# A change to a kernel

A Trainium2 kernel in Tile. Each change is traced through the code before it is run; then its result is given, and at the end why.

## The inputs

From the reference program:

~~~python
kernel_name = 'mk_conv_attn_hybrid_d2_conv_nhwc256_362c03'
~~~

The reference program's inputs, by name, type and shape:

~~~text
x: float32 [1, 64, 64, 256]
L0_conv_W1: float32 [256, 256, 1, 1]
L0_conv_W3: float32 [256, 256, 3, 3]
L0_conv_W5: float32 [256, 256, 5, 5]
L0_conv_Wdw: float32 [768, 1, 3, 3]
L0_conv_Wproj: float32 [256, 256, 1, 1]
L0_conv_temperature: float32 [8, 1, 1]
L1_attn_in_proj_w: float32 [2, 1024, 256]
L1_attn_conv_w: float32 [2, 512, 4]
L1_attn_conv_b: float32 [2, 512]
L1_attn_x_proj_w: float32 [2, 48, 512]
L1_attn_dt_proj_w: float32 [2, 512, 16]
L1_attn_dt_proj_b: float32 [2, 512]
L1_attn_A_log: float32 [2, 512, 16]
L1_attn_Dp: float32 [2, 512]
L1_attn_out_proj_w: float32 [2, 256, 512]
L1_attn_ln_g: float32 [256]
L1_attn_ln_b: float32 [256]
L1_attn_w1: float32 [512, 256]
L1_attn_b1: float32 [512]
L1_attn_w2: float32 [256, 512]
L1_attn_b2: float32 [256]
L1_ffn_Wr: float32 [256, 8]
L1_ffn_br: float32 [8]
L1_ffn_W1: float32 [8, 256, 512]
L1_ffn_b1: float32 [8, 512]
L1_ffn_W2: float32 [8, 512, 256]
L1_ffn_b2: float32 [8, 256]
L1_ffn_gamma: float32 [256]
L1_ffn_beta: float32 [256]
~~~

## The kernel

This version passes the check below. Parts that the changes do not touch are left out, as marked.

~~~python
from contextlib import ExitStack
import concourse.bass as bass
import concourse.tile as tile
from concourse import mybir
from concourse._compat import with_exitstack
from concourse.masks import make_identity
FP = mybir.dt.float32
BF = mybir.dt.bfloat16
I32 = mybir.dt.int32
U32 = mybir.dt.uint32
AF = mybir.ActivationFunctionType
ALU = mybir.AluOpType
AX = mybir.AxisListType
PSUM = bass.MemoryType.PSUM
DRAM = bass.MemoryType.DRAM
P = 128
H = W = 64
NT = H * W
C = 256
CT = C // P
N = 512
NCH = NT // N
NB = NT // P
ROWS = N // W
# ... lines 25 to 28 left out
ET = DI // P
DS = 16
DR = 16
# ... lines 32 to 46 left out
def step(gen, n=1):
    for _ in range(n):
        if gen is None or next(gen, StopIteration) is StopIteration:
            return False
    return True
def drain(gen):
    while step(gen):
        pass
class Ctx:
    def __init__(self, tc, pool, rows, small, gmat):
# ... lines 57 to 63 left out
        self.ident = pool.tile([P, P], FP, name="ident")
# ... lines 65 to 76 left out
def layer_norm(cx, pool, new_psum, src, dst, mul=None, rest=0):
    nc = cx.nc
    ps = new_psum()
    for t in range(CT):
        nc.tensor.matmul(ps, cx.mean_mat, src[:, t, :], start=t == 0, stop=t == CT - 1)
    yield
    xc = pool.tile([P, CT, N], FP, name="ln_xc", tag="ln_xc", bufs=1)
    nc.vector.tensor_tensor(xc, src, ps[:, None, :].to_broadcast([P, CT, N]), ALU.subtract)
    yield
    nc.scalar.activation(dst, xc, AF.Square)
    yield
    ps = new_psum()
    for t in range(CT):
        nc.tensor.matmul(ps, cx.mean_mat, dst[:, t, :], start=t == 0, stop=t == CT - 1)
    yield
    rstd = pool.tile([P, N], FP, name="ln_rstd", tag="ln_rstd", bufs=1)
    nc.scalar.activation(rstd[0:1, :], ps[0:1, :], AF.Identity, bias=cx.eps[0:1, :])
    row = cx.rows.tile([1, N], FP, name="ln_row", tag="ln_row", bufs=2)
    nc.sync.dma_start(out=row, in_=rstd[0:1, :])
    few = pool.tile([P, N // P], FP, name="ln_few", tag="ln_few", bufs=1)
    nc.sync.dma_start(out=few, in_=row.rearrange("o (p j) -> (o p) j", p=P))
    for _ in range(1 + rest):
        yield
    nc.gpsimd.tensor_tensor(few, few, cx.minus_half, ALU.pow)
    inv = cx.rows.tile([1, N], FP, name="ln_inv", tag="ln_inv", bufs=2)
    nc.sync.dma_start(out=inv.rearrange("o (p j) -> (o p) j", p=P), in_=few)
    nc.sync.dma_start(out=rstd, in_=inv.to_broadcast([P, N]))
    for _ in range(1 + rest):
# ... lines 105 to 140 stand in the diff
        heads = one.tile([P, 32], FP, name="heads")
        pick = one.tile([P, P], FP, name="pick")
        nc.vector.tensor_reduce(
            pick.rearrange("p (a b) -> p a b", b=32)[:, :, 0:1], cx.ident.rearrange("p (a b) -> p a b", b=32),
            AX.X, ALU.add,
        )
        nc.vector.tensor_copy(
# ... lines 148 to 159 stand in the diff
        KS = {"k": 3, "v": 5}
# ... lines 161 to 185 stand in the diff
            if kind == "v":
                plus(y, w[1], w[3])
                plus(x, x, w[4])
# ... lines 189 to 194 stand in the diff
                if kind == "k":
                    madd(x, w_[2], 4.0, w_[0])
# ... lines 197 to 285 stand in the diff
                    if kind != "q":
                        if (kind, t) not in ready:
                            break
                        u = us[at["load"]] = up.tile([P, 5, C], FP, name="u", tag="u")
                        outer = {0: 0, PTS[kind][-1]: KS[kind] - 1}
                        nc.sync.dma_start(
                            out=u[:, 0 : KS[kind], :],
                            in_=RAW[kind][t, outer[i]] if i in outer else UD[kind][t][i - 1],
                        )
                    at["load"] += 1
                n = at["job"]
                (kind, half, t), i = jobs[n]
                if n - at["used"] >= depth or n >= at["load"] or (kind != "q" and (kind, half, i) not in V):
# ... lines 299 to 309 stand in the diff
                    for dy in range(k):
                        for ci in range(CT):
                            nc.tensor.matmul(
                                rows4(ps), u[:, dy, P * ci : P * ci + P], v[:, dy : dy + HR, ci, :],
                                start=dy + ci == 0, stop=dy == k - 1 and ci == CT - 1,
                            )
# ... lines 316 to 329 stand in the diff
                nc.scalar.copy(c, two)
                plus(a, rows4(one_), rows4(c))
                plus(b, rows4(one_), rows4(c), ALU.subtract)
            f = ((-0.25, -0.5, -1.0, -2.0),) if kind == "k" else (
# ... lines 334 to 515 stand in the diff
        qp = ctx.enter_context(tc.tile_pool(name="b_q", bufs=2))
        ep = ctx.enter_context(tc.tile_pool(name="b_e", bufs=10))
        sp = ctx.enter_context(tc.tile_pool(name="b_s", bufs=6))
        sm = ctx.enter_context(tc.tile_pool(name="b_sm", bufs=2))
        op = ctx.enter_context(tc.tile_pool(name="b_o", bufs=2))
        tl = ctx.enter_context(tc.tile_pool(name="b_tl", bufs=1))
        psc = ctx.enter_context(tc.tile_pool(name="b_psc", bufs=3, space=PSUM))
        pav = ctx.enter_context(tc.tile_pool(name="b_pav", bufs=1, space=PSUM))
        wpj = one.tile([P, CT, C], FP, name="wpj")
# ... lines 525 to 533 stand in the diff
        def load_q(c):
            q_t = qp.tile([P, CT, N], FP, name="q", tag="q")
            for t in range(CT):
                nc.sync.dma_start(out=q_t[:, t, :], in_=qd[t][:, N * c : N * c + N])
            return q_t
        def project(c, oT):
            xr = tl.tile([P, CT, N], FP, name="xr", tag="xr")
            nc.sync.dma_start(out=xr, in_=xT[:, N * c : N * c + N].rearrange("(t p) n -> p t n", p=P))
            yield
            ps = pair()
            for co in range(CT):
                for t in range(CT):
                    nc.tensor.matmul(
                        ps[:, co, :], wpj[:, t, P * co : P * co + P], oT[:, t, :],
# ... lines 548 to 551 left out
            nc.vector.tensor_tensor(x1, xr, ps, ALU.add)
            nc.sync.dma_start(out=x1d[c], in_=x1)
            yield
            u = tl.tile([P, CT, N], FP, name="u", tag="u")
            yield from layer_norm(cx, tl, lambda: pair()[:, 0, :], x1, u)
            nc.sync.dma_start(out=ud[c], in_=u)
            yield
        def add(xs, ys):
            out = []
            for x, y in zip(xs, ys):
                out.append(sp.tile([P, 2, N], FP, name="s", tag="s"))
                nc.vector.tensor_tensor(out[-1], x, y, ALU.add)
            return out
        def weigh(g, kb, es):
# ... lines 566 to 571 left out
            if kb == NB - 1:
                g.o = sm.tile([P, N], FP, name="o", tag="o")
                nc.scalar.copy(g.o, g.av)
        def sum_up(g, kb, ss):
# ... lines 576 to 579 left out
                    g.den[32 * h : 32 * h + 32, :], ones, ss[h // 2][:, h % 2, :],
                    start=kb == 3, stop=kb == NB - 1,
                )
            if kb == NB - 1:
                rs = sm.tile([P, N], FP, name="rs", tag="rs")
                nc.vector.reciprocal(rs, g.den)
                nc.vector.tensor_tensor(g.oT[:, g.t, :], g.o, rs, ALU.mult)
# ... lines 587 to 593 stand in the diff
                q_next = load_q(c + 1)
            oT = op.tile([P, CT, N], FP, name="oT", tag="oT")
            for t in range(CT):
                g, four = Group(t, oT), []
                for kb in range(NB):
                    ps = [pair(), pair()]
                    for h in range(4):
                        r = slice(32 * h, 32 * h + 32)
                        nc.tensor.matmul(
                            ps[h // 2][:, h % 2, :], kS[r, t, P * kb : P * kb + P], q_t[r, t, :],
# ... lines 604 to 606 left out
                    for i in range(2):
                        e = ep.tile([P, 2, N], FP, name="e", tag="e")
                        nc.scalar.activation(e, ps[i], AF.Exp)
                        es.append(e)
                    if last is not None:
                        weigh(*last)
                    if kb == 0:
                        g.av = pav.tile([P, N], FP, name="av", tag="av")
                    if due is not None and kb % 4 == 2:
                        sum_up(*due)
                        if kb == 2 and t == 0:
                            queue.append(project(c - 1, due[0].oT))
                    last = (g, kb, es)
                    four.append(es)
                    if len(four) == 2:
                        first = add(*four)
                    elif len(four) == 4:
                        second = add(*four[2:])
                        for x, y in zip(first, second):
                            nc.vector.tensor_tensor(x, x, y, ALU.add)
                        due, four = (g, kb, first), []
# ... lines 628 to 631 left out
        for task in queue + [project(NCH - 1, due[0].oT)]:
            drain(task)
def general_attention_phase(cx, xT, wproj, over, qs, qd, kd, vd, md, x1d, ud):
    nc, tc = cx.nc, cx.tc
    with tc.tile_pool(name="g_q", bufs=2) as pool:
# ... lines 637 to 641 left out
    with ExitStack() as ctx:
        one = ctx.enter_context(tc.tile_pool(name="g_one", bufs=1))
# ... lines 644 to 646 left out
        tl = ctx.enter_context(tc.tile_pool(name="g_tl", bufs=1))
        psc = ctx.enter_context(tc.tile_pool(name="g_psc", bufs=2, space=PSUM))
        pav = ctx.enter_context(tc.tile_pool(name="g_pav", bufs=2, space=PSUM))
        pmx = ctx.enter_context(tc.tile_pool(name="g_pmx", bufs=1, space=PSUM))
# ... lines 651 to 710 left out
        def project(c):
            xr = tl.tile([P, CT, N], FP, name="xr", tag="xr")
# ... lines 713 to 727 left out
            yield from layer_norm(cx, tl, lambda: pmx.tile([P, 2, N], FP, name="mx", tag="mx")[:, 0, :], x1, u)
# ... lines 729 to 740 left out
        drain(maxima(0))
        behind = None
        for p in range(4):
# ... lines 744 to 747 left out
            for c in range(NCH):
# ... lines 749 to 758 left out
                last = None
                for kb in range(NB):
# ... lines 761 to 769 left out
                    last = (kb, e)
# ... lines 771 to 779 left out
                if p == 3:
                    drain(behind)
                    behind = project(c)
            drain(behind)
def mamba_phase(cx, w_in, w_x, w_dt, w_out, w1, w2, x1d, ud, bcd, dtd, x2d, u2d, usum):
    nc, tc = cx.nc, cx.tc
    with ExitStack() as ctx:
        one = ctx.enter_context(tc.tile_pool(name="c_one", bufs=1))
        pr = ctx.enter_context(tc.tile_pool(name="c_pr", bufs=2))
        sp = ctx.enter_context(tc.tile_pool(name="c_sp", bufs=1))
# ... lines 790 to 793 left out
        tl = ctx.enter_context(tc.tile_pool(name="c_tl", bufs=1))
        pda = ctx.enter_context(tc.tile_pool(name="c_pda", bufs=2, space=PSUM))
        py = ctx.enter_context(tc.tile_pool(name="c_py", bufs=1, space=PSUM))
        pmm = ctx.enter_context(tc.tile_pool(name="c_pmm", bufs=2, space=PSUM))
        ptl = ctx.enter_context(tc.tile_pool(name="c_ptl", bufs=1, space=PSUM))
        win, wx, wout, aneg, halo, state, taps = [], [], [], [], [], [], []
        for d in range(2):
# ... lines 801 to 817 left out
            tp = one.tile([P, ET * 4, P], FP, name=f"taps{d}")
# ... lines 819 to 868 left out
        def prepare(i):
# ... lines 870 to 905 left out
            at = 0 if d else DR
# ... lines 907 to 947 left out
        def load_bc(i):
            tiles = []
# ... lines 950 to 957 left out
        def load_dt(i, e, j):
            tiles = []
# ... lines 960 to 1027 left out
        slots = [
            (i, e, k, j) for i in range(2 * NCH) for e in range(ET) for k in range(SQ) for j in (0, 2)
        ]
        SPS = ET * SQ * 2
        gots, bcs, dts, m_of, das, us, ys, hs = {}, {}, {}, {}, {}, {}, {}, {}
# ... lines 1033 to 1061 left out
        def sum_states(n):
            i, e, k, _ = slots[n]
# ... lines 1064 to 1081 left out
        with tc.manual_schedule(engines=ORDERED):
            load_u(0)
            drain(prepare(0))
# ... lines 1085 to 1091 left out
            for n, (i, e, k, j) in enumerate(slots):
                at = n % SPS
# ... lines 1094 to 1098 left out
                if nxt[0] < 2 * NCH:
                    if (k, j) == (SQ - 2, 0):
                        if e == ET - 1:
                            drain(prep)
# ... lines 1103 to 1122 left out
            drain(output(2 * NCH - 1))
            for t in tails:
                drain(t)
            drain(tail(NCH - 1))
def expert_phase(cx, experts, x2d, u2d, usum, outT):
    nc, tc = cx.nc, cx.tc
    with ExitStack() as ctx:
        one = ctx.enter_context(tc.tile_pool(name="d_one", bufs=1))
        io = ctx.enter_context(tc.tile_pool(name="d_io", bufs=3))
        hp = ctx.enter_context(tc.tile_pool(name="d_h", bufs=2))
        tl = ctx.enter_context(tc.tile_pool(name="d_tl", bufs=2))
        pmm = ctx.enter_context(tc.tile_pool(name="d_pmm", bufs=4, space=PSUM))
        po = ctx.enter_context(tc.tile_pool(name="d_po", bufs=2, space=PSUM))
        pln = ctx.enter_context(tc.tile_pool(name="d_pln", bufs=2, space=PSUM))
# ... lines 1137 to 1140 left out
        ps = pln.tile([P, N], FP, name="ln", tag="ln")
# ... lines 1142 to 1189 left out
        for k in range(2):
            row = one.tile([P, 1], U32, name=f"row{k}")
# ... lines 1192 to 1214 left out
        def finish(c, r, x):
            o = io.tile([P, CT, N], FP, name="o", tag="o")
            yield from layer_norm(cx, tl, lambda: pln.tile([P, N], FP, name="ln", tag="ln"), r, o)
# ... lines 1218 to 1225 left out
        for c in range(NCH):
# ... lines 1227 to 1249 left out
            drain(behind)
            behind = finish(c, r, x)
        drain(behind)
# ... lines 1253 to 1256 left out
):
    const = ctx.enter_context(tc.tile_pool(name="const", bufs=1))
    dram = ctx.enter_context(tc.tile_pool(name="dram", bufs=1, space=DRAM))
    nc = tc.nc
    cx = Ctx(tc, const, dram, small, gmat)
    usum = const.tile([P, CT, NCH], FP, name="usum")
    def scratch(n, shape, nm):
        return [dram.tile(shape, FP, name=f"{nm}{i}") for i in range(n)]
    qd = scratch(CT, [P, NT], "qd")
    kd = scratch(CT, [P, NT], "kd")
    qg = scratch(CT, [P, NT], "qg")
    md = scratch(4, [64, P], "md")
    x1d = scratch(NCH, [P, CT, N], "x1d")
    ud = scratch(NCH, [P, CT, N], "ud")
    bcd, dtd = scratch(2 * NCH, [2 * DS, N], "bcd"), scratch(4 * NCH, [ET, 32, 4, N], "dtd")
    x2d = scratch(NCH, [P, CT, N], "x2d")
    u2d = scratch(NCH, [P, CT, N], "u2d")
    vd = scratch(CT, [P, NB, P], "vd")
    uk = [scratch(4, [P, 3, C], f"uk{co}") for co in range(CT)]
    uv = [scratch(6, [P, 5, C], f"uv{co}") for co in range(CT)]
    x1g, ug, x2g, u2g, bcg, dtg = (
        scratch(NCH, [P, CT, N], "x1g"), scratch(NCH, [P, CT, N], "ug"), scratch(NCH, [P, CT, N], "x2g"),
        scratch(NCH, [P, CT, N], "u2g"), scratch(2 * NCH, [2 * DS, N], "bcg"),
        scratch(4 * NCH, [ET, 32, 4, N], "dtg"),
    )
    temp = const.tile([P, CT], FP, name="temp")
    nc.vector.tensor_scalar(temp, cx.col("temp", 0, CT), SAFE, -SAFE, ALU.min, ALU.max)
    over = const.tile([P, CT], FP, name="over")
    nc.vector.tensor_scalar(over, cx.col("temp", 0, CT), -1.0, None, ALU.mult)
    nc.vector.tensor_tensor(over, over, cx.col("temp", 0, CT), ALU.max)
    nc.vector.tensor_scalar(over, over, 1.0 / SAFE, 1.0, ALU.mult, ALU.max)
    hot = const.tile([P, NE], FP, name="hot")
    nc.vector.tensor_scalar(hot, cx.col("heads", 0, NE), -1.0, None, ALU.mult)
    nc.vector.tensor_tensor(hot, hot, cx.col("heads", 0, NE), ALU.max)
    hottest = const.tile([P, 1], FP, name="hottest")
# ... lines 1292 to 1301 stand in the diff
        general_attention_phase(cx, xT, wproj, over, qd, qg, kd, vd, md, x1g, ug)
        mamba_phase(cx, w_in, w_x, w_dt, w_out, w_m1, w_m2, x1g, ug, bcg, dtg, x2g, u2g, usum)
        expert_phase(cx, experts, x2g, u2g, usum, outT)
def _layout(i):
    import numpy as np
    def chan(a):
        a = a.reshape(-1, P, *a.shape[1:])
# ... lines 1309 to 1315 left out
    def conv_w(w):
        k = w.shape[-1]
        return w.reshape(CT, P, CT, P, k, k).transpose(0, 5, 3, 4, 2, 1).reshape(CT, k, P, k, C)
# ... lines 1319 to 1323 left out
    fields = {
        "wdw": chan(i["L0_conv_Wdw"].reshape(3 * C, 9)),
        "temp": chan(np.repeat(i["L0_conv_temperature"].reshape(-1), 32)),
        "lng": chan(i[a + "ln_g"]), "lnb": chan(i[a + "ln_b"]), "b1": chan(i[a + "b1"]), "b2": chan(i[a + "b2"]),
        "wr": chan(i[f + "Wr"]), "gamma": chan(i[f + "gamma"]), "beta": chan(i[f + "beta"]),
        "br": np.repeat(i[f + "br"][None, :], P, axis=0),
        "heads": np.repeat(i["L0_conv_temperature"].reshape(1, -1), P, axis=0),
# ... lines 1331 to 1375 left out
~~~

## The check

Each version is built for the chip and then run in the instruction-level simulator with its race detector on. The run must end, and the outputs must be finite and agree with the reference within bounds. A version can fail by a data race, a semaphore race, a deadlock, NaN or inf, wrong values, a read of memory that it has not written, or a refusal by the build. The simulator fills memory that was never written with NaN and refuses most reads of bytes that still belong to an earlier tile. Tile gives a tile its slot at its first write; tiles of one tag take their slots in the order in which the code first writes them, while other ready work may be reordered; a deadlock over slots is found when the kernel is built.

## Change 1, to the kernel above

~~~diff
--- before.py
+++ after.py
@@ -105,36 +105,36 @@
         yield
     (mul or nc.vector).tensor_tensor(dst, xc, rstd[:, None, :].to_broadcast([P, CT, N]), ALU.mult)
     yield
-def conv_phase(cx, xT, w1, w3, w5, temp, qd, kd, vd, uk, uv, kS):
+def conv_phase(cx, xT, w1, w3, w5, temp, qd, kd, vd, uk, uv):
     nc, tc = cx.nc, cx.tc
     HR = 32
     LAG = 24
     TX = W // 4
     with ExitStack() as ctx:
         one = ctx.enter_context(tc.tile_pool(name="a_one", bufs=1))
-        vp = ctx.enter_context(tc.tile_pool(name="a_v", bufs=1))
         up = ctx.enter_context(tc.tile_pool(name="a_u", bufs=3))
+        rp = ctx.enter_context(tc.tile_pool(name="a_r", bufs=1))
         tp = ctx.enter_context(tc.tile_pool(name="a_t", bufs=6))
-        accp = ctx.enter_context(tc.tile_pool(name="a_acc", bufs=2))
-        pcv = ctx.enter_context(tc.tile_pool(name="a_pcv", bufs=5, space=PSUM))
-        pms = ctx.enter_context(tc.tile_pool(name="a_pms", bufs=3, space=PSUM))
-        xs = [kS[:, t, :].rearrange("p (h w) -> p h w", w=W) for t in range(CT)]
+        accp = ctx.enter_context(tc.tile_pool(name="a_acc", bufs=3))
+        pcv = ctx.enter_context(tc.tile_pool(name="a_pcv", bufs=4, space=PSUM))
+        pms = ctx.enter_context(tc.tile_pool(name="a_pms", bufs=1, space=PSUM))
+        place = [one.tile([P, 36 * CT * TX], FP, name=f"v{i}") for i in range(9)]
         for t in range(CT):
-            for half in range(2):
+            for b in range(4):
                 nc.sync.dma_start(
-                    out=kS[:, t, 2048 * half : 2048 * half + 2048],
-                    in_=xT[P * t : P * t + P, 2048 * half : 2048 * half + 2048],
-                )
-        xpad = one.tile([P, H + 4, CT, W + 4], FP, name="xpad")
+                    out=place[4 * t + b][:, 0 : 16 * W], in_=xT[P * t : P * t + P, 16 * W * b : 16 * W * (b + 1)]
+                )
+        xpad = one.tile([P, H + 4, CT, 4, TX + 1], FP, name="xpad")
         nc.gpsimd.memset(xpad[:, 0:2], 0.0)
         nc.gpsimd.memset(xpad[:, H + 2 : H + 4], 0.0)
-        nc.gpsimd.memset(xpad[:, 2 : H + 2, :, 0:2], 0.0)
-        nc.gpsimd.memset(xpad[:, 2 : H + 2, :, W + 2 : W + 4], 0.0)
-        pad = one.tile([P, HR + 10, W + 2], FP, name="pad")
-        nc.gpsimd.memset(pad[:, :, 0], 0.0)
-        nc.gpsimd.memset(pad[:, :, W + 1], 0.0)
-        nc.gpsimd.memset(pad[:, HR + 9, :], 0.0)
-        edges = {k: one.tile([P, 9, W], FP, name=f"edge{i}") for i, k in enumerate((0, 1, "q"))}
+        nc.gpsimd.memset(xpad[:, 2 : H + 2, :, 0:2, 0], 0.0)
+        nc.gpsimd.memset(xpad[:, 2 : H + 2, :, 2:4, TX], 0.0)
+        pads = [one.tile([P, HR + 10, 6, TX], FP, name=f"pad{i}") for i in range(2)]
+        for pad in pads:
+            nc.gpsimd.memset(pad[:, :, 0, 0], 0.0)
+            nc.gpsimd.memset(pad[:, :, 5, TX - 1], 0.0)
+        edges = {k: one.tile([P, 9, 6, TX], FP, name=f"edge{i}") for i, k in enumerate((0, 1, "q"))}
+        out_t = one.tile([P, 4 * N], FP, name="out_t")
         wq = one.tile([P, CT, C], FP, name="wq")
         for t in range(CT):
             nc.sync.dma_start(out=wq[:, t, :], in_=w1[t, 0, :, 0, :])
@@ -148,12 +148,29 @@
             heads.rearrange("p (a b) -> p a b", b=8),
             pick.rearrange("p (a b) -> p a b", b=32)[:, :, 0:1].to_broadcast([P, 4, 8]),
         )
+        first_of = one.tile([P, 32], FP, name="first_of")
+        nc.vector.memset(first_of, 0.0)
+        for h in range(4):
+            nc.vector.memset(first_of[:, 8 * h : 8 * h + 1], 1.0)
         rep = one.tile([P, 4], FP, name="rep")
         for h in range(4):
             nc.vector.tensor_reduce(
                 rep[:, h : h + 1], cx.ident.rearrange("p (j a) -> p a j", a=32)[:, 8 * h, :], AX.X, ALU.add
             )
         nc.vector.tensor_copy(pick.rearrange("p (a b) -> p a b", b=32), rep[:, :, None].to_broadcast([P, 4, 32]))
+        pick_q = []
+        for t in range(CT):
+            x = tp.tile([P, 4, 32], FP, name="px", tag="t")
+            nc.vector.tensor_scalar(
+                x, heads[:, None, :].to_broadcast([P, 4, 32]), temp[:, t : t + 1], None, ALU.mult
+            )
+            y = one.tile([P, 4, 32], FP, name=f"px{t}")
+            nc.vector.tensor_tensor(y, x, first_of[:, None, :].to_broadcast([P, 4, 32]), ALU.mult)
+            ps = pms.tile([P, N], FP, name="ps", tag=f"ps{t}")
+            nc.tensor.transpose(ps[:, 0:P], y.rearrange("p a b -> p (a b)"), cx.ident)
+            pq = one.tile([P, P], FP, name=f"pick_q{t}")
+            nc.vector.tensor_copy(pq, ps[:, 0:P])
+            pick_q.append(pq)
         wdw = one.tile([P, 54], FP, name="wdw_s")
         for kind, f in ((0, 1.0), (1, -1.0 / 6.0), (2, -2.0 / 9.0)):
             nc.vector.tensor_scalar(wdw[:, 18 * kind : 18 * kind + 18], cx.col("wdw", 18 * kind, 18), f, None, ALU.mult)
@@ -161,25 +178,23 @@
         PTS = {"k": (1, 2, 3, 4, 0, 5), "v": (1, 2, 3, 4, 5, 6, 0, 7)}
         RAW = {"k": w3, "v": w5}
         UD = {"k": uk, "v": uv}
-        def scratch():
-            return vp.tile([P, CT * 36 * TX * 2], FP, name="w", tag="w")
         def madd(out, x, f, y):
             nc.vector.scalar_tensor_tensor(out, x, f, y, ALU.mult, ALU.add)
         def plus(out, x, y, op=ALU.add):
             nc.vector.tensor_tensor(out, x, y, op)
-        def load_raw(kind, co, dy, tag):
+        def load_raw(kind, co, dy, pool=rp, tag="wr"):
             n = KS[kind]
-            r = vp.tile([P, 5, C], FP, name="wr", tag=tag)
-            nc.sync.dma_start(out=r[:, 0:n, :], in_=RAW[kind][co, :, :, dy, :].rearrange("x p c -> p x c"))
+            r = pool.tile([P, 5, C], FP, name="wr", tag=tag)
+            nc.gpsimd.dma_start(out=r[:, 0:n, :], in_=RAW[kind][co, :, :, dy, :].rearrange("x p c -> p x c"))
             return r
         def weights(kind, co, dy, r):
-            s = scratch()
-            x, y = s[:, 0:C], s[:, C : 2 * C]
+            s = tp.tile([P, 2, C], FP, name="wx", tag="t")
+            x, y = s[:, 0, :], s[:, 1, :]
             w = [r[:, i, :] for i in range(KS[kind])]
             def pair(i):
                 o = tp.tile([P, 2, C], FP, name="wo", tag="t")
                 return o, lambda: [
-                    nc.sync.dma_start(out=UD[kind][co][i + v - 1][:, dy, :], in_=o[:, v, :]) for v in range(2)
+                    nc.gpsimd.dma_start(out=UD[kind][co][i + v - 1][:, dy, :], in_=o[:, v, :]) for v in range(2)
                 ]
             o, store = pair(1)
             plus(x, w[0], w[2])
@@ -189,6 +204,7 @@
             plus(o[:, 0, :], x, y if kind == "v" else w[1])
             plus(o[:, 1, :], x, y if kind == "v" else w[1], ALU.subtract)
             store()
+            yield
             for i in (3, 5) if kind == "v" else (3,):
                 o, store = pair(i)
                 w_ = w if i == 3 else w[::-1]
@@ -197,89 +213,103 @@
                     odd = w_[1]
                 else:
                     madd(x, w_[4], 4.0, w_[2])
-                    madd(y, w_[3] if i == 3 else w_[3], 4.0, w_[1])
+                    madd(y, w_[3], 4.0, w_[1])
                     madd(x, x, 4.0, w_[0])
                     odd = y
                 madd(o[:, 0, :], odd, 2.0, x)
                 madd(o[:, 1, :], odd, -2.0, x)
                 store()
-        V = {}
-        def tiles(kind, half, *pts):
-            n = HR + KS[kind] - 1
-            out = []
-            for i in pts:
-                v = V[kind, half, i] = vp.tile([P, 36, CT, TX], FP, name=f"v{i}", tag=f"v{i}")
-                out.append(v[:, 0:n].rearrange("p r t j -> p (r t) j"))
-            return out
+                yield
+        V, free = {}, list(range(9))
         def inputs(kind, half):
             n = HR + KS[kind] - 1
             o = 3 - KS[kind] // 2 - 1
-            xr = xpad[:, HR * half + o : HR * half + o + n].rearrange("p r t w -> p (r t) w")
-            d = [xr[:, :, o + i : o + i + 4 * TX - 3 : 4] for i in range(8 if kind == "v" else 6)]
-            def temps():
-                s = scratch().rearrange("p (e n) -> p e n", e=2)[:, :, 0 : CT * n * TX]
-                return [s[:, e, :].rearrange("p (r j) -> p r j", j=TX) for e in range(2)]
-            e, f = temps()
-            a, b = tiles(kind, half, 1, 2)
+            xr = xpad[:, HR * half + o : HR * half + o + n].rearrange("p r t s e -> p (r t) s e")
+            d = []
+            for i in range(8 if kind == "v" else 6):
+                c = i if kind == "v" else i + 1
+                d.append(xr[:, :, c % 4, c // 4 : c // 4 + TX])
+            def at_place(i):
+                return place[i][:, 0 : n * CT * TX].rearrange("p (r j) -> p r j", j=TX)
+            def stand(i, s):
+                V[kind, half, i] = place[s].rearrange("p (r t j) -> p r t j", t=CT, j=TX)
+                where[kind, half, i] = s
+            for a in range(1, 7 if kind == "v" else 5, 2):
+                while len(free) < 3:
+                    yield False
+                pe, pf, pa = free[:3]
+                del free[:3]
+                e, f, x = at_place(pe), at_place(pf), at_place(pa)
+                if a == 1 and kind == "v":
+                    plus(e, d[2], d[6])
+                    plus(f, d[1], d[5])
+                    yield True
+                    madd(e, d[4], -4.25, e)
+                    madd(f, d[3], -4.25, f)
+                elif a == 1:
+                    madd(e, d[2], -4.0, d[4])
+                    madd(f, d[1], -4.0, d[3])
+                elif a == 3 and kind == "v":
+                    madd(e, d[6], 4.0, d[2])
+                    madd(f, d[5], 4.0, d[1])
+                    yield True
+                    madd(e, d[4], -5.0, e)
+                    madd(f, d[3], -5.0, f)
+                elif a == 3:
+                    plus(e, d[4], d[2], ALU.subtract)
+                    plus(f, d[3], d[1], ALU.subtract)
+                else:
+                    madd(e, d[2], 4.0, d[6])
+                    madd(f, d[1], 4.0, d[5])
+                    yield True
+                    madd(e, d[4], -5.0, e)
+                    madd(f, d[3], -5.0, f)
+                yield True
+                if a == 1:
+                    plus(x, e, f)
+                    plus(f, e, f, ALU.subtract)
+                elif a == 3:
+                    madd(x, f, 2.0, e)
+                    madd(f, f, -2.0, e)
+                else:
+                    madd(x, e, 2.0, f)
+                    nc.vector.scalar_tensor_tensor(f, e, 2.0, f, ALU.mult, ALU.subtract)
+                free.append(pe)
+                stand(a, pa)
+                stand(a + 1, pf)
+                yield True
+            while len(free) < 2:
+                yield False
+            pe, pf = free[:2]
+            del free[:2]
+            e, f = at_place(pe), at_place(pf)
             if kind == "v":
-                plus(e, d[2], d[6])
-                plus(f, d[1], d[5])
-                madd(e, d[4], -4.25, e)
-                madd(f, d[3], -4.25, f)
-            else:
-                madd(e, d[2], -4.0, d[4])
-                madd(f, d[1], -4.0, d[3])
-            plus(a, e, f)
-            plus(b, e, f, ALU.subtract)
-            yield
-            e, f = temps()
-            a, b = tiles(kind, half, 3, 4)
-            if kind == "v":
-                madd(e, d[6], 4.0, d[2])
-                madd(f, d[5], 4.0, d[1])
-                madd(e, d[4], -5.0, e)
-                madd(f, d[3], -5.0, f)
-            else:
-                plus(e, d[4], d[2], ALU.subtract)
-                plus(f, d[3], d[1], ALU.subtract)
-            madd(a, f, 2.0, e)
-            madd(b, f, -2.0, e)
-            yield
-            if kind == "v":
-                e, f = temps()
-                a, b = tiles(kind, half, 5, 6)
-                madd(e, d[2], 4.0, d[6])
-                madd(f, d[1], 4.0, d[5])
-                madd(e, d[4], -5.0, e)
-                madd(f, d[3], -5.0, f)
-                madd(a, e, 2.0, f)
-                nc.vector.scalar_tensor_tensor(b, e, 2.0, f, ALU.mult, ALU.subtract)
-                yield
-                e, f = temps()
-                a, b = tiles(kind, half, 0, 7)
                 plus(e, d[2], d[4], ALU.subtract)
                 plus(f, d[3], d[5], ALU.subtract)
+                yield True
                 madd(e, e, 5.25, d[6])
                 madd(f, f, 5.25, d[7])
-                plus(a, e, d[0], ALU.subtract)
-                plus(b, f, d[1], ALU.subtract)
+                yield True
+                plus(e, e, d[0], ALU.subtract)
+                plus(f, f, d[1], ALU.subtract)
             else:
-                e, f = temps()
-                a, b = tiles(kind, half, 0, 5)
                 madd(e, d[0], 4.0, d[4])
                 madd(f, d[1], 4.0, d[5])
-                madd(a, d[2], -5.0, e)
-                madd(b, d[3], -5.0, f)
-            yield
+                yield True
+                madd(e, d[2], -5.0, e)
+                madd(f, d[3], -5.0, f)
+            stand(0, pe)
+            stand(PTS[kind][-1], pf)
+            yield True
         units = [("k", h, t) for h in range(2) for t in range(CT)]
         for i in range(4):
             units += [("q", i % 2, i // 2), ("v", i // 2, i % 2)]
         jobs = [
             (u, i) for u in units for i in (range(4) if u[0] == "q" else PTS[u[0]])
         ]
-        ready, us, ms = set(), {}, {}
+        ready, us, ms, where = set(), {}, {}, {}
         at = {"load": 0, "job": 0, "used": 0}
-        def feed(depth=4):
+        def feed(depth=3):
             while at["job"] < len(jobs):
                 while at["load"] < min(at["job"] + 3, len(jobs)):
                     (kind, half, t), i = jobs[at["load"]]
@@ -299,11 +329,11 @@
                     return
                 ps = ms[n] = pcv.tile([P, N], FP, name="cv", tag="cv")
                 if kind == "q":
-                    r = 2 + HR * half + ROWS * i
+                    r, s = 2 + HR * half + 16 * (i // 2), 2 - 2 * (i % 2)
                     for ci in range(CT):
                         nc.tensor.matmul(
-                            ps.rearrange("p (h w) -> p h w", w=W), wq[:, t, P * ci : P * ci + P],
-                            xpad[:, r : r + ROWS, ci, 2 : W + 2], start=ci == 0, stop=ci == CT - 1,
+                            ps.rearrange("p (h s j) -> p h s j", s=2, j=TX), wq[:, t, P * ci : P * ci + P],
+                            xpad[:, r : r + 16, ci, s : s + 2, i % 2 : i % 2 + TX], start=ci == 0, stop=ci == CT - 1,
                         )
                 else:
                     k, u, v = KS[kind], us.pop(n), V[kind, half, i]
@@ -316,14 +346,20 @@
                 at["job"] += 1
         def product():
             feed()
+            while at["used"] not in ms:
+                assert step_fill()
+                feed()
+            n = at["used"]
             at["used"] += 1
-            return ms.pop(at["used"] - 1)
+            (kind, half, t), i = jobs[n]
+            if kind != "q" and t == CT - 1:
+                free.append(where.pop((kind, half, i)))
+            return ms.pop(n)
         def rows4(x):
             return x.rearrange("p (r j) -> p r j", j=TX)
-        def transform_out(kind, r0, hook):
-            s = scratch()
-            p, q, r, m = [rows4(s[:, N * i : N * i + N]) for i in range(4)]
-            y = [pad[:, r0 : r0 + HR, 1 + i : 2 + i + 4 * TX - 4 : 4] for i in range(4)]
+        def transform_out(kind, pad, r0):
+            p, q, r, m = [rows4(out_t[:, N * i : N * i + N]) for i in range(4)]
+            y = [pad[:, r0 : r0 + HR, 1 + i, :] for i in range(4)]
             def pair(a, b):
                 one_, two = product(), product()
                 c = tp.tile([P, N], FP, name="c", tag="t")
@@ -334,182 +370,213 @@
                 (-1 / 80, -1 / 40, -1 / 20, -1 / 10), (-1 / 10, -1 / 20, -1 / 40, -1 / 80)
             )
             pair(p, q)
+            yield
             for n, fs in enumerate(f):
                 pair(r, m)
                 madd(y[1], m, fs[1], y[1] if n else q)
                 madd(y[2], r, fs[2], y[2] if n else p)
                 madd(q, m, fs[3], q)
                 madd(p, r, fs[0], p)
-                if n == 0:
-                    hook()
+                yield
             lo, hi = (-1.5, -6.0) if kind == "k" else (4.5, -4.5)
             madd(y[0], rows4(product()), lo, p)
             madd(y[3], rows4(product()), hi, q)
-        def depthwise(kind, half, t, dst):
+            sides(pad, r0)
+            yield
+        def sides(pad, r0):
+            nc.scalar.copy(pad[:, r0 : r0 + HR, 0, 1:TX], pad[:, r0 : r0 + HR, 4, 0 : TX - 1])
+            nc.scalar.copy(pad[:, r0 : r0 + HR, 5, 0 : TX - 1], pad[:, r0 : r0 + HR, 1, 1:TX])
+        def depthwise(kind, half, t, pad):
             row0, n = (LAG, H - LAG) if half else (0, LAG)
             ch = {"q": 0, "k": CT, "v": 2 * CT}[kind] + t
-            off = LAG if half else 0
-            cuts = [(row0, n // 2), (row0 + n // 2, n // 2)]
-            def piece(row, m, tap):
+            dst = accp.tile([P, (H - LAG) * W], FP, name="acc", tag="acc")
+            def piece(b, tap):
                 dy, dx = divmod(tap, 3)
+                m = n // 2
                 return (
-                    dst[:, (row - row0) * W : (row - row0 + m) * W].rearrange("p (h w) -> p h w", w=W),
-                    pad[:, row + dy - off : row + dy - off + m, dx : dx + W], wdw[:, 9 * ch + tap : 9 * ch + tap + 1],
-                )
-            o, src, w_ap = piece(*cuts[1], 0)
-            nc.scalar.activation(o, src, AF.Copy, scale=w_ap)
-            o, src, w_ap = piece(*cuts[0], 0)
-            nc.vector.tensor_scalar(o, src, w_ap, None, ALU.mult)
-            for row, m in cuts:
+                    dst[:, m * W * b : m * W * (b + 1)].rearrange("p (h w) -> p h w", w=W),
+                    pad[:, m * b + dy : m * b + dy + m, dx : dx + 4, :].rearrange("p h s j -> p h (s j)"),
+                    wdw[:, 9 * ch + tap : 9 * ch + tap + 1],
+                )
+            for b in range(2):
+                o, src, w_ap = piece(b, 0)
+                nc.scalar.activation(o, src, AF.Copy, scale=w_ap)
+            for b in range(2):
                 for tap in range(1, 9):
-                    o, src, w_ap = piece(row, m, tap)
+                    o, src, w_ap = piece(b, tap)
                     nc.vector.scalar_tensor_tensor(o, src, w_ap, o, ALU.mult, ALU.add)
-        def norm_sums(chunks):
-            ps = pms.tile([P, N], FP, name="ps", tag="ps")
+                    yield
+                if kind == "v":
+                    turn(dst, t, row0 * W // P, n * W // P // 2 * b, n * W // P // 2)
+            if kind != "v":
+                c0 = row0 // ROWS
+                rows_left.extend((dst[:, N * j : N * j + N], kind, t, c0 + j) for j in range(n // ROWS))
+                if not busy:
+                    norm_sums()
+        def norm_sums():
+            chunks = rows_left[:3]
+            del rows_left[:3]
+            busy[:] = chunks
+            if not chunks:
+                return
+            ps = pms.tile([P, N], FP, name="ps", tag="ps0")
             for j, (a, _, _, _) in enumerate(chunks):
                 sq = tp.tile([P, N], FP, name="sq", tag="t")
                 nc.scalar.activation(sq, a, AF.Square)
                 nc.tensor.matmul(ps[32 * j : 32 * j + 32, :], heads, sq, start=True, stop=True)
-            return ps
+            later(lambda: norm_inverse(chunks, ps))
         def norm_inverse(chunks, ps):
             n = 32 * len(chunks)
-            rn = tp.tile([P, N], FP, name="rn", tag="t")
+            rn = rp.tile([P, N], FP, name="rn", tag="rn")
             nc.vector.tensor_scalar(rn[0:n, :], ps[0:n, :], 1e-24, None, ALU.max)
             nc.scalar.activation(rn[0:n, :], rn[0:n, :], AF.Sqrt)
             nc.vector.reciprocal(rn[0:n, :], rn[0:n, :])
-            return rn
-        def norm_apply(chunks, rn):
-            for j, (a, kind, t, c) in enumerate(chunks):
-                ps = pms.tile([P, N], FP, name="ps", tag="ps")
+            back = []
+            for j, (_, kind, t, _) in enumerate(chunks):
+                back.append(pms.tile([P, N], FP, name="ps", tag=f"ps{j}"))
                 r = slice(32 * j, 32 * j + 32)
-                nc.tensor.matmul(ps, pick[r, :], rn[r, :], start=True, stop=True)
+                nc.tensor.matmul(back[j], (pick_q[t] if kind == "q" else pick)[r, :], rn[r, :], start=True, stop=True)
+            later(lambda: norm_apply(chunks, back))
+        def norm_apply(chunks, back):
+            for (a, kind, t, c), ps in zip(chunks, back):
+                plus(a, a, ps, ALU.mult)
                 if kind == "q":
-                    nc.vector.scalar_tensor_tensor(a, a, temp[:, t : t + 1], ps, ALU.mult, ALU.mult)
-                else:
-                    plus(a, a, ps, ALU.mult)
-                nc.sync.dma_start(out=(qd if kind == "q" else kd)[t][:, N * c : N * c + N], in_=a)
-        def turn(acc, t, half):
-            b0, n = (LAG * W // P, (H - LAG) * W // P) if half else (0, LAG * W // P)
-            for g in range(0, n, 4):
-                ps = pms.tile([P, 4, P], FP, name="ps", tag="ps")
-                for i in range(4):
+                    s = tp.tile([P, N], FP, name="qo", tag="t")
+                    nc.scalar.copy(
+                        s.rearrange("p (h j r) -> p h r j", j=TX, r=4), a.rearrange("p (h r j) -> p h r j", r=4, j=TX)
+                    )
+                    a = s
+                nc.gpsimd.dma_start(out=(qd if kind == "q" else kd)[t][:, N * c : N * c + N], in_=a)
+            norm_sums()
+        def turn(acc, t, at0, b0, n):
+            for g in range(b0, b0 + n, 4):
+                m = min(4, b0 + n - g)
+                ps = pms.tile([P, 4, P], FP, name="tr", tag="tr")
+                for i in range(m):
                     nc.tensor.transpose(ps[:, i, :], acc[:, P * (g + i) : P * (g + i + 1)], cx.ident)
                 s = tp.tile([P, 4, P], FP, name="vs", tag="t")
-                nc.scalar.copy(s, ps)
-                nc.sync.dma_start(out=vd[t][:, b0 + g : b0 + g + 4, :], in_=s)
+                nc.scalar.copy(s[:, 0:m, :], ps[:, 0:m, :])
+                nc.gpsimd.dma_start(out=vd[t][:, at0 + g : at0 + g + m, :], in_=s[:, 0:m, :])
+        rows_left, busy, events, clock = [], [], [], [0]
+        def later(f, lag=1):
+            events.append((clock[0] + lag, f))
+        def tick():
+            clock[0] += 1
+            due = [f for n, f in events if n <= clock[0]]
+            events[:] = [(n, f) for n, f in events if n > clock[0]]
+            for f in due:
+                f()
         with tc.manual_schedule(engines=ORDERED):
-            raw = [load_raw("k", 0, dy, f"v{5 + dy}") for dy in range(3)]
+            raw = [load_raw("k", 0, dy, accp, "acc") for dy in range(2)] + [load_raw("k", 0, 2)]
             mv = one.tile([P, CT, 2], FP, name="mv")
             stats = one.tile([P, CT, NCH, 6], FP, name="stats")
             for t in range(CT):
                 for c in range(NCH):
-                    nc.vector.bn_stats(stats[:, t, c, :], kS[:, t, N * c : N * c + N])
+                    nc.vector.bn_stats(stats[:, t, c, :], place[4 * t + c // 2][:, N * (c % 2) : N * (c % 2) + N])
                 nc.vector.bn_aggr(mv[:, t, :], stats[:, t].rearrange("p c s -> p (c s)"))
             gmean = one.tile([P, CT], FP, name="gmean")
             grstd = one.tile([P, CT], FP, name="grstd")
-            ps = pms.tile([P, N], FP, name="ps", tag="ps")
+            gbias = one.tile([P, CT], FP, name="gbias")
+            ps = pms.tile([P, N], FP, name="ps", tag="ps0")
             nc.tensor.matmul(ps[:, 0:CT], cx.gmat, mv[:, :, 0], start=True, stop=True)
-            weights("k", 0, 0, raw[0])
+            drain(weights("k", 0, 0, raw[0]))
             nc.vector.tensor_copy(gmean, ps[:, 0:CT])
             dm = one.tile([P, CT], FP, name="dm")
             nc.vector.tensor_tensor(dm, mv[:, :, 0], gmean, ALU.subtract)
             nc.vector.tensor_tensor(dm, dm, dm, ALU.mult)
             nc.vector.tensor_tensor(dm, dm, mv[:, :, 1], ALU.add)
-            ps = pms.tile([P, N], FP, name="ps", tag="ps")
+            ps = pms.tile([P, N], FP, name="ps", tag="ps1")
             nc.tensor.matmul(ps[:, 0:CT], cx.gmat, dm, start=True, stop=True)
             nc.scalar.activation(grstd, ps[:, 0:CT], AF.Sqrt, bias=cx.eps)
-            weights("k", 0, 1, raw[1])
-            weights("k", 0, 2, raw[2])
+            drain(weights("k", 0, 1, raw[1]))
+            nc.vector.reciprocal(grstd, grstd)
+            nc.vector.scalar_tensor_tensor(gbias, gmean, -1.0, grstd, ALU.mult, ALU.mult)
+            def normalise(b):
+                for t in range(CT):
+                    x = place[4 * t + b][:, 0 : 16 * W].rearrange("p (h j r) -> p h r j", j=TX, r=4)
+                    for s in range(2):
+                        out = xpad[:, 2 + 16 * b : 18 + 16 * b, t, 2 - 2 * s : 4 - 2 * s, s : s + TX]
+                        x_s = x[:, :, 2 * s : 2 * s + 2, :]
+                        if t == 0:
+                            nc.vector.tensor_scalar(
+                                out, x_s, gmean[:, t : t + 1], grstd[:, t : t + 1], ALU.subtract, ALU.mult
+                            )
+                        else:
+                            nc.scalar.activation(
+                                out, x_s, AF.Identity, scale=grstd[:, t : t + 1], bias=gbias[:, t : t + 1]
+                            )
+            for b in range(3):
+                normalise(b)
+            drain(weights("k", 0, 2, raw[2]))
             ready.add(("k", 0))
-            nc.vector.reciprocal(grstd, grstd)
-            def normalise(r, n):
-                for t in range(CT):
-                    nc.vector.tensor_scalar(
-                        xpad[:, 2 + r : 2 + r + n, t, 2 : W + 2], xs[t][:, r : r + n, :],
-                        gmean[:, t : t + 1], grstd[:, t : t + 1], ALU.subtract, ALU.mult,
-                    )
-            pieces = [("k", 1, dy) for dy in range(3)] + [("v", co, dy) for co in range(CT) for dy in range(5)]
-            waiting = []
-            def more(n=1):
-                for _ in range(n):
-                    if not waiting and pieces:
-                        waiting.append((*pieces[0], load_raw(*pieces.pop(0), "wr")))
-                    if waiting:
-                        kind, co, dy, r = waiting.pop()
-                        weights(kind, co, dy, r)
-                        if dy == KS[kind] - 1:
-                            ready.add((kind, co))
-                        if pieces:
-                            waiting.append((*pieces[0], load_raw(*pieces.pop(0), "wr")))
-            normalise(0, HR + 2)
             first = inputs("k", 0)
-            step(first)
-            feed()
-            more()
-            step(first)
-            normalise(HR + 2, H - HR - 2)
-            more()
-            step(first)
-            more()
-            sums, ready_norms, rows_left = [], [], []
-            def close_norms():
-                while sums:
-                    chunks, ps = sums.pop(0)
-                    ready_norms.append((chunks, norm_inverse(chunks, ps)))
-            fill = {
-                ("k", 0, 0): [1, 1], ("k", 0, 1): [1, ("k", 1), 1], ("k", 1, 0): [1, 1], ("k", 1, 1): [1, ("v", 0), 1],
-                ("q", 0, 0): [1], ("v", 0, 0): [1], ("q", 1, 0): [1], ("v", 0, 1): [("v", 1)],
-            }
-            for kind, half, t in units:
-                r0 = 9 if half else 1
+            for _ in range(2):
+                step(first)
+            normalise(3)
+            def all_weights(pieces):
+                r = load_raw(*pieces[0])
+                for n, p in enumerate(pieces):
+                    yield from (True for _ in weights(*p, r))
+                    if n + 1 < len(pieces):
+                        r = load_raw(*pieces[n + 1])
+                    if p[2] == KS[p[0]] - 1:
+                        ready.add(p[0:2])
+            fills = [
+                first, all_weights([("k", 1, dy) for dy in range(3)]), inputs("k", 1),
+                all_weights([("v", 0, dy) for dy in range(5)]), inputs("v", 0),
+                all_weights([("v", 1, dy) for dy in range(5)]), inputs("v", 1),
+            ]
+            def step_fill():
+                while fills:
+                    r = next(fills[0], None)
+                    if r is not None:
+                        return r
+                    fills.pop(0)
+                return False
+            share = {"k": 6, "q": 4, "v": 3}
+            before = None
+            for n, (kind, half, t) in enumerate(units):
+                pad, r0 = pads[n % 2], 9 if half else 1
                 edge = edges["q" if kind == "q" else t]
                 if half:
-                    nc.scalar.copy(pad[:, 0:9, 1 : W + 1], edge)
+                    nc.scalar.copy(pad[:, 0:9], edge)
+                    nc.gpsimd.memset(pad[:, HR + 9, :, :], 0.0)
                 else:
-                    nc.gpsimd.memset(pad[:, 0, :], 0.0)
+                    nc.gpsimd.memset(pad[:, 0, :, :], 0.0)
                 if kind == "q":
-                    for c in range(4):
-                        ps = product()
-                        nc.scalar.copy(
-                            pad[:, r0 + ROWS * c : r0 + ROWS * c + ROWS, 1 : W + 1], ps.rearrange("p (h w) -> p h w", w=W)
-                        )
-                    close_norms()
+                    def evacuate():
+                        for i in range(4):
+                            r = r0 + 16 * (i // 2)
+                            nc.scalar.copy(
+                                pad[:, r : r + 16, 1 + 2 * (i % 2) : 3 + 2 * (i % 2), :],
+                                product().rearrange("p (h s j) -> p h s j", s=2, j=TX),
+                            )
+                        sides(pad, r0)
+                        yield
+                    main, groups = evacuate(), 1
                 else:
-                    transform_out(kind, r0, close_norms)
-                feed()
+                    main, groups = transform_out(kind, pad, r0), len(PTS[kind]) // 2
+                for g in range(groups):
+                    step(main)
+                    feed()
+                    tick()
+                    for _ in range(-(-18 // groups)):
+                        step(before)
+                    for _ in range(share[kind]):
+                        step_fill()
+                    feed()
+                drain(main)
+                drain(before)
                 if not half:
-                    nc.scalar.copy(edge, pad[:, LAG : LAG + 9, 1 : W + 1])
-                for f in fill.get((kind, half, t), []):
-                    if f == 1:
-                        more()
-                    else:
-                        for _ in inputs(*f):
-                            feed()
-                        feed()
-                row0, n = (LAG, H - LAG) if half else (0, LAG)
-                if kind == "k":
-                    dst = kS[:, t, row0 * W : (row0 + n) * W]
-                else:
-                    dst = accp.tile([P, (H - LAG) * W], FP, name="acc", tag="acc")
-                depthwise(kind, half, t, dst)
-                while ready_norms:
-                    norm_apply(*ready_norms.pop(0))
-                if kind == "v":
-                    turn(dst, t, half)
-                else:
-                    c0 = row0 // ROWS
-                    rows_left += [(dst[:, N * j : N * j + N], kind, t, c0 + j) for j in range(n // ROWS)]
-                    last = (kind, half, t) == ("k", 1, 1)
-                    while len(rows_left) > 3 or rows_left and (kind == "q" or last):
-                        sums.append((rows_left[:4], norm_sums(rows_left[:4])))
-                        rows_left = rows_left[4:]
-            close_norms()
-            while ready_norms:
-                norm_apply(*ready_norms.pop(0))
+                    nc.scalar.copy(edge, pad[:, LAG : LAG + 9])
+                before = depthwise(kind, half, t, pad)
+            drain(before)
+            while events:
+                tick()
 class Group:
     def __init__(self, t, oT):
         self.t, self.oT = t, oT
-def attention_phase(cx, xT, wproj, qd, kS, vd, x1d, ud):
+def attention_phase(cx, xT, wproj, qd, kd, vd, x1d, ud):
     nc, tc = cx.nc, cx.tc
     with ExitStack() as ctx:
         one = ctx.enter_context(tc.tile_pool(name="b_one", bufs=1))
@@ -525,9 +592,11 @@
         nc.sync.dma_start(out=wpj, in_=wproj)
         ones = one.tile([P, 32], FP, name="ones")
         nc.vector.memset(ones, 1.0)
+        kS = one.tile([P, CT, NT], FP, name="kS")
         vT = one.tile([P, NB, C], FP, name="vT")
-        def load_v(t):
+        def load_kv(t):
             for b in range(0, NB, 8):
+                nc.sync.dma_start(out=kS[:, t, P * b : P * b + 8 * P], in_=kd[t][:, P * b : P * b + 8 * P])
                 nc.sync.dma_start(out=vT[:, b : b + 8, P * t : P * t + P], in_=vd[t][:, b : b + 8, :])
         def pair():
             return psc.tile([P, 2, N], FP, name="sc", tag="sc")
@@ -587,7 +656,7 @@
         behind, last, due, queue = None, None, None, []
         q_next = load_q(0)
         for t in range(CT):
-            load_v(t)
+            load_kv(t)
         for c in range(NCH):
             q_t = q_next
             if c + 1 < NCH:
@@ -1292,10 +1361,8 @@
     nc.vector.tensor_reduce(hottest, hot, AX.X, ALU.max)
     beyond = const.tile([P, 1], I32, name="beyond")
     nc.vector.tensor_scalar(beyond, hottest, SAFE, None, ALU.is_gt)
-    with tc.tile_pool(name="kv", bufs=1) as kv:
-        kS = kv.tile([P, CT, NT], FP, name="kS")
-        conv_phase(cx, xT, w1, w3, w5, temp, qd, kd, vd, uk, uv, kS)
-        attention_phase(cx, xT, wproj, qd, kS, vd, x1d, ud)
+    conv_phase(cx, xT, w1, w3, w5, temp, qd, kd, vd, uk, uv)
+    attention_phase(cx, xT, wproj, qd, kd, vd, x1d, ud)
     mamba_phase(cx, w_in, w_x, w_dt, w_out, w_m1, w_m2, x1d, ud, bcd, dtd, x2d, u2d, usum)
     expert_phase(cx, experts, x2d, u2d, usum, outT)
     with tc.If(nc.values_load(beyond[0:1, 0:1]) > 0):
~~~

### Trace

1. Hunks, in order.
- 105: `kS` leaves `conv_phase`. Nine fixed `place` tiles replace pool `a_v`. New pool `a_r`. `a_acc` goes 2→3, `a_pcv` 5→4, `a_pms` 3→1. `xpad` becomes [68,2,4,17]. New: two `pads`, `out_t`.
- 148: `first_of` and `pick_q`, through PSUM tags `ps0`, `ps1`.
- 161, 189: `load_raw` and the weight stores move to the gpsimd queue. `weights` becomes a generator with its scratch in tag "t".
- 197: `inputs` draws from a `free` list. `feed` depth goes 4→3.
- 299: new q matmul view.
- 316: `product` frees places. `y` is laid out by phase.
- 334: `sides`, `depthwise`, the norm chain (tags ps0–2, tr, rn, acc), the main loop.
- 525, 587: `kS` is loaded from `kd`.
- 1292: pool `kv` is removed.

2. PSUM. `a_pcv` takes 4 banks; ps0, ps1, ps2 and tr take one each: 8 of 8. Within `pair`, `product` pops one tile, then `feed` runs until `n - used >= 3`. After the second `product`, `used` was u+1 at feed time, so jobs up to u+3 exist: u..u+3 is 4 tiles. The `feed()` after `step(main)` comes after the readers of u and u+1. In the last group `madd(y[0], product())` reads at once. Four slots suffice.

3. SBUF in the conv phase, bytes per partition.
- place 9×4608 = 41472; xpad 68×2×4×17×4 = 36992; pads 2×42×96×4 = 32256; edges 3×9×96×4 = 10368; out_t 8192; wq 2048.
- a_u 15360; a_r 5120+2048; a_t 6×2048 = 12288; a_acc 3×10240 = 30720.
- heads, pick, first_of, px, pick_q, wdw, stats: about 3500.
- Sum about 200400, or 195.7 KiB, against the roughly 208 KiB usable that the Trainium skill's "SBUF — State Buffer" gives. The `const` pool (lines left out) must fit in the remaining 12 KiB; `ident` is 512 B. The attention phase holds the same `kS` bytes as before.

4. Is `xpad` fully written? Padded column c = 4e+s is image column c−2. `normalise` with s=0 writes image phases 0,1 to slots 2:4, e 0:16, so c = w+2. With s=1 it writes phases 2,3 to slots 0:2, e 1:17: w = 4j+2 gives c = 4(j+1). The memsets cover slots 0:2 at e=0 and slots 2:4 at e=16. `d[i]` uses c=i for v and c=i+1 for k, equal to the old offset o = 0 and 1. The largest slice is c=7, e 1:17, in bounds.

5. Is a place overwritten before `normalise(3)` reads place[3] and place[7]? `first` takes places 0,1,2. Its two steps write e, f, then x; those blocks were read by `normalise(0..2)`. The rows read are 1..34, image rows up to 32, in block 2. `normalise(3)` follows, and only then does `first` take 3,4,5. Closed by program order.

6. Place budget. k half 0: take 0,1,2, return 0; take 3,4,5, return 3; free is [6,7,8,0,3]; take 6,7; three remain. `inputs("k",1)` a=1 runs, one is left, and it yields False until unit (k,0,1) frees. For v: 9→7→5→3 free, then the final two leave 1. A place is freed in `product` with `t == CT-1`, after its matmuls were traced, so the later overwrite is a tracked write-after-read.

7. Can `assert step_fill()` trip? In (k,0,0) the first `product` steps `first` until V(1) stands: True each time. In unit (k,0,1), frees per group are 2,2,2, with 6 fills after each, which completes `inputs("k",1)`. `inputs("v",0)` progresses during (k,1,1): five pieces of 3 yields cost 15 steps first. When (v,0,0) starts, `inputs("v",0)` has already finished, so its `product` calls need no fill. The same holds for (v,1,0), once (v,0,1) has freed all 8. For (k,1,0) all of half 0 is freed. The fills are ordered so that the weights precede their need. Closed.

8. Matmul operands. q: the rhs is [16, 2, 16], 512 columns. For i even: s=2, e 0:16, image phases 0,1, written to pad slots 1,2. For i odd: s=0, e 1:17, phases 2,3, slots 3,4. Correct. `wq[:, t, P*ci...]` is unchanged.

9. `depthwise`. Slot 0 is phase 3 shifted right, slot 5 is phase 0 shifted left; the corners are memset once. An edge copy brings zero corners with it. Half 0: n=24, m=12, rows ≤25 of the written 0..32. `edge` takes rows 24..32, image rows 23..31. Half 1: pad row 0 is image row 23, outputs 24..63, rows ≤41, and row 41 is memset. The view `dx:dx+4` "(s j)" is contiguous. It yields 16 times; `drain(before)` ends it before pad n%2 is reused. Edge key t is shared by k and v: (k,0,t) is consumed by (k,1,t) before (v,0,t) writes. q order is (0,t0),(1,t0),(0,t1),(1,t1), so one edge serves.

10. Token order. k and v come out as (h, r, j). Both are permuted alike inside each 64-token row, and `turn` blocks of 128 tokens match the `kd` columns; the softmax sum over keys is unchanged. q is un-permuted by the `qo` copy. `turn` half 0: 6 blocks per b, groups 4+2; half 1: `at0`=12, 10 blocks, groups 4,4,2, up to block 31.

11. Norm matmul output at partitions 0, 32, 64 of one bank, full-height contraction, column tiles only. The `back[j]` matmuls are different row tiles, a case "PSUM — Partial Sum Buffer" of the Trainium skill forbids within one bank; each has its own tag ps0..ps2. `back[0]` reuses ps0 after the `max` has read it. Legal. `pick_q[t][r,:]`: y[p,a,b] = heads[p,b]·temp·first_of[b], transposed gives row 32a+b, column p, nonzero for b = 8·head(p). This matches `pick` times `temp`.

12. Do acc slots deadlock? A `dst` holds until `norm_apply` reads it, and ticks occur per group: k 3, v 4, q 1. `depthwise` of unit n allocates in unit n+1's group 0, after the tick.
- Unit 1: acc0 allocated, 6 steps per group, finishes in group 2 (tick 3 of the unit past); sums start.
- Unit 2: acc1. Tick 1 inverse, tick 2 apply acc0, `norm_sums` finds nothing and `busy` clears. acc1 sums start in group 2.
- Unit 3: acc2 (5 chunks). acc1 is applied at tick 2. acc2 sums start at the end.
- Unit 4 (q, one tick): inverse. acc3 allocated in acc0's slot, free; finishes while busy; rows_left holds 2+5.
- Unit 5 (v, four ticks): t1 applies 3; next batch is 2 of acc2 and 1 of acc3. acc4 (q) takes acc1's slot; live are 2,3,4. t3 frees acc2. The next batch is inverted at t4; left are 1 of acc3 and 3 of acc4.
- Unit 6 (q): tick applies; the batch is acc3's last plus 2 of acc4. acc5 (v) allocated: live 3,4,5. It finishes within 18 steps and is turned.
- Unit 7: t1 inverse; acc6 allocated with 3 and 4 live. Tile allocates from a free pool, so acc5's slot serves once `turn` ends, which waits on nothing later. t2 frees acc3; t4 frees acc4. acc6 finishes in group 3 after t4, so its sums start.
- Unit 8: inverse; acc7 (v). Unit 9: t1 applies, acc8; t3 frees acc6. Later units are lighter. The final `while events` empties the rows.
The peak is three.

13. Tag "t" tiles are read within their own traced step: `weights` scratch spans yields, one live of six. Tag "wr": the next load is traced after the readers of the previous one. The raw tiles in acc are consumed before acc0.

14. Attention: `load_kv` reads `kd`, fully written in 8 chunks per t through tracked DRAM tiles. Gpsimd DMAs have SBUF sources and no cast.

15. No fault follows from the printed lines. The riskiest access is the acc6 allocation in unit 7, closed by `turn(dst, ...)` releasing acc5 inside unit 6; the SBUF margin comes second. The version should pass; a slot deadlock or a space refusal is the residual risk.

Verdict before the run: it passes the check (chance of passing: 66 in 100).

### Result

The version passed the check.

## Why change 1 passed

A near version deadlocked:

~~~text
DeadlockException: Deadlock detected!
Tile acc_1031 (needed by I-1032, InstActivation from kernel.py::403) is waiting for a slot of tag 'acc' (without tag= or offset=, a tile's tag is its name) of pool 'a_acc' (bufs=2); all of that tag's slots are held by acc_671, acc_873.
Tile u_1165 (needed by I-1166, InstDMACopy from kernel.py::321) is waiting for a slot of tag 'u' (without tag= or offset=, a tile's tag is its name) of pool 'a_u' (bufs=3); all of that tag's slots are held by u_1060, u_1086, u_1094.
[cut]
~~~

From that version to this one (the hunks that bear on the fault; 4 others are left out):

~~~diff
--- before.py
+++ after.py
@@ -116,7 +116,7 @@
         rp = ctx.enter_context(tc.tile_pool(name="a_r", bufs=1))
         tp = ctx.enter_context(tc.tile_pool(name="a_t", bufs=6))
-        accp = ctx.enter_context(tc.tile_pool(name="a_acc", bufs=2))
-        pcv = ctx.enter_context(tc.tile_pool(name="a_pcv", bufs=5, space=PSUM))
-        pms = ctx.enter_context(tc.tile_pool(name="a_pms", bufs=3, space=PSUM))
+        accp = ctx.enter_context(tc.tile_pool(name="a_acc", bufs=3))
+        pcv = ctx.enter_context(tc.tile_pool(name="a_pcv", bufs=4, space=PSUM))
+        pms = ctx.enter_context(tc.tile_pool(name="a_pms", bufs=1, space=PSUM))
         place = [one.tile([P, 36 * CT * TX], FP, name=f"v{i}") for i in range(9)]
         for t in range(CT):
@@ -412,9 +412,13 @@
                 c0 = row0 // ROWS
                 rows_left.extend((dst[:, N * j : N * j + N], kind, t, c0 + j) for j in range(n // ROWS))
-                while rows_left:
-                    norm_sums(rows_left[:4])
-                    del rows_left[:4]
-        def norm_sums(chunks):
-            ps = pms.tile([P, N], FP, name="ps", tag="ps")
+                if not busy:
+                    norm_sums()
+        def norm_sums():
+            chunks = rows_left[:3]
+            del rows_left[:3]
+            busy[:] = chunks
+            if not chunks:
+                return
+            ps = pms.tile([P, N], FP, name="ps", tag="ps0")
             for j, (a, _, _, _) in enumerate(chunks):
                 sq = tp.tile([P, N], FP, name="sq", tag="t")
@@ -424,20 +428,16 @@
         def norm_inverse(chunks, ps):
             n = 32 * len(chunks)
-            rn = rp.tile([P, N], FP, name="rn", tag="rn", bufs=2)
+            rn = rp.tile([P, N], FP, name="rn", tag="rn")
             nc.vector.tensor_scalar(rn[0:n, :], ps[0:n, :], 1e-24, None, ALU.max)
             nc.scalar.activation(rn[0:n, :], rn[0:n, :], AF.Sqrt)
             nc.vector.reciprocal(rn[0:n, :], rn[0:n, :])
-            norm_back(chunks, rn, 0)
-        def norm_back(chunks, rn, j0):
-            got = []
-            for j in range(j0, min(j0 + 2, len(chunks))):
-                kind, t = chunks[j][1:3]
-                ps = pms.tile([P, N], FP, name="ps", tag="ps")
+            back = []
+            for j, (_, kind, t, _) in enumerate(chunks):
+                back.append(pms.tile([P, N], FP, name="ps", tag=f"ps{j}"))
                 r = slice(32 * j, 32 * j + 32)
-                nc.tensor.matmul(ps, (pick_q[t] if kind == "q" else pick)[r, :], rn[r, :], start=True, stop=True)
-                got.append((chunks[j], ps))
-            later(lambda: norm_apply(chunks, rn, j0 + 2, got))
-        def norm_apply(chunks, rn, j0, got):
-            for (a, kind, t, c), ps in got:
+                nc.tensor.matmul(back[j], (pick_q[t] if kind == "q" else pick)[r, :], rn[r, :], start=True, stop=True)
+            later(lambda: norm_apply(chunks, back))
+        def norm_apply(chunks, back):
+            for (a, kind, t, c), ps in zip(chunks, back):
                 plus(a, a, ps, ALU.mult)
                 if kind == "q":
@@ -448,10 +448,9 @@
                     a = s
                 nc.gpsimd.dma_start(out=(qd if kind == "q" else kd)[t][:, N * c : N * c + N], in_=a)
-            if j0 < len(chunks):
-                norm_back(chunks, rn, j0)
+            norm_sums()
         def turn(acc, t, at0, b0, n):
             for g in range(b0, b0 + n, 4):
                 m = min(4, b0 + n - g)
-                ps = pms.tile([P, 4, P], FP, name="ps", tag="ps")
+                ps = pms.tile([P, 4, P], FP, name="tr", tag="tr")
                 for i in range(m):
                     nc.tensor.transpose(ps[:, i, :], acc[:, P * (g + i) : P * (g + i + 1)], cx.ident)
@@ -459,6 +458,6 @@
                 nc.scalar.copy(s[:, 0:m, :], ps[:, 0:m, :])
                 nc.gpsimd.dma_start(out=vd[t][:, at0 + g : at0 + g + m, :], in_=s[:, 0:m, :])
-        rows_left, events, clock = [], [], [0]
-        def later(f, lag=2):
+        rows_left, busy, events, clock = [], [], [], [0]
+        def later(f, lag=1):
             events.append((clock[0] + lag, f))
         def tick():
~~~

The tightest place is tag "acc" of pool `a_acc`. Each `depthwise` takes a `dst` there; a k or q tile stays until `norm_apply` has read its last chunk, ticks later. The rule comes from the message: a new tile waits while all `bufs` slots of its tag are held.

In the near version (`bufs=2`, `lag=2`, two chunks per apply) the first `dst` is summed after tick 6, inverted at tick 8 and applied at ticks 10 and 12. The third `dst` is first written after tick 10, by `nc.scalar.activation(o, src, AF.Copy, scale=w_ap)`. That is likely I-1032, with acc_671 and acc_873 the first two. The releasing `plus(a, a, ps, ALU.mult)` is traced behind the third tile's own taps inside `manual_schedule`. The wait of u_1165 likely follows from this.

Here `lag=1` and a `norm_apply` that takes a whole batch at once (at most three, `rows_left[:3]`) release the first `dst` at tick 8. The peak is three live tiles, in both v units of half 0 and the q unit between them, and `bufs=3` covers it. `bufs=2` with the new chain would fall short at (v,0,0); not run.

The original kernel also has `bufs=2`. There k results went to `kS`, and `norm_apply` and `turn` were traced before the next q tile was written.

On a chip. No chip run of this version is shown, and a pass in the simulator leaves that open.

The trace in hindsight. The forecast was right. Step 12 decided it; its ticks and its peak of three recount. The pass settles two doubts for the build: acc6 can take the slot that acc5 released, and SBUF fits.

Step 7 is false in "steps `first` until V(1) stands": the two `step(first)` before `normalise(3)` already run `stand(1)` and `stand(2)`, so that `product` needs zero fills. Step 14 is false in "Gpsimd DMAs have SBUF sources": `load_raw` reads `RAW[kind]` from DRAM. Neither changes the outcome.

Step 3 rested on the left-out `const` pool, step 12 on the left-out `ORDERED`; its slot names ("acc0's slot", "acc1's slot") were guesses.

To carry over. When a change defers a tile's last reader through a tick or callback queue inside an ordered schedule, run the ticks by hand and count the live tiles of that tag at each first write. The peak must not exceed `bufs` where, as here, the releasing reader is traced behind the new tile's own instructions on the same engine.
